# A change to a kernel

A Trainium2 kernel in Tile. Each change is traced through the code before it is run; then its result is given, and at the end why.

## The inputs

The reference program's inputs, by name, type and shape:

~~~text
x: float32 [128, 128, 256]
adj: float32 [128, 128, 128]
L0_gnn_w_se: float32 [3, 256]
L0_gnn_b_se: float32 [3]
L0_gnn_conv1_w: float32 [256, 256, 1]
L0_gnn_bn1_g: float32 [256]
L0_gnn_bn1_b: float32 [256]
L0_gnn_bn1_m: float32 [256]
L0_gnn_bn1_v: float32 [256]
L0_gnn_conv2_w: float32 [256, 256, 17]
L0_gnn_bn2_g: float32 [256]
L0_gnn_bn2_b: float32 [256]
L0_gnn_bn2_m: float32 [256]
L0_gnn_bn2_v: float32 [256]
L0_gnn_w_msg: float32 [256, 256]
L0_gnn_b_msg: float32 [256]
L0_gnn_w_ih: float32 [768, 512]
L0_gnn_b_ih: float32 [768]
L0_gnn_w_hh: float32 [768, 256]
L0_gnn_b_hh: float32 [768]
L1_gnn_W1: float32 [5, 256, 512]
L1_gnn_b1: float32 [5, 512]
L1_gnn_W2: float32 [5, 512, 256]
L1_gnn_b2: float32 [5, 256]
L1_gnn_fusion_w: float32 [5]
~~~

## The kernel

This version passes the check below. Parts that the changes do not touch are left out, as marked.

~~~python
from contextlib import ExitStack
import numpy as np
import concourse.bass as bass
import concourse.tile as tile
from concourse import mybir
from concourse._compat import with_exitstack
FP = mybir.dt.float32
AF = mybir.ActivationFunctionType
ALU = mybir.AluOpType
PSUM = bass.MemoryType.PSUM
DRAM = bass.MemoryType.DRAM
B, N, D = 128, 128, 256
TAPS, PAD = 17, 8
HID = 512
EPS = 1e-5
P = 128
GB = 4
NQ = B // GB
F = 80
OB = F - TAPS + 1
NB = N // OB
BG = P // NB
BQ = BG // GB
NBAT = B // BG
NF = F // 2 - 1
SB = 16
QS = SB // GB
NBLK = B // SB
GROUPS = [list(range(25)), list(range(9)), [0, 9, 10, 11, 12, 13, 14],
          [6, 7, 8, 12, 13, 14], [3, 4, 5, 9, 10, 11]]
NG = len(GROUPS)
SIZES = [len(g) for g in GROUPS]
OFFS = [sum(SIZES[:i]) for i in range(NG)]
NR = sum(SIZES)
NN = 25
RP = 64
WIDE = 32
def _runs():
    out = []
    for g, nodes in enumerate(GROUPS):
        i = 0
        while i < len(nodes):
            j = i
            while j + 1 < len(nodes) and nodes[j + 1] == nodes[j] + 1:
                j += 1
            out.append((OFFS[g] + i, nodes[i], j - i + 1))
            i = j + 1
    return out
# ... lines 49 to 74 left out
def _constants():
    row_node = [n for g in GROUPS for n in g]
    row_group = [i for i, g in enumerate(GROUPS) for _ in g]
    fwd, inv, tap = _fourier()
    parts = {
# ... lines 80 to 97 left out
    for j in range(GB):
        for role, factors in roles.items():
            for ch in range(3):
                k = WIDE * j + 3 * role + ch
                parts["sel"][ch, k] = 1
                parts["emb"][k] = np.array(factors).T.reshape(-1)
    for r, (n, g) in enumerate(zip(row_node, row_group)):
        for s in range(2):
            k = s * RP + r
# ... lines 107 to 115 left out
    at, o = {}, 0
    for name, a in parts.items():
        at[name] = (o, o + a.shape[1])
        o += a.shape[1]
    return np.concatenate(list(parts.values()), 1).astype(np.float32), at
CONSTS, CAT = _constants()
CFIRST = CAT["tap"][1]
VECS = [("bn1_g", 2), ("bn1_b", 2), ("bn1_m", 2), ("bn1_v", 2), ("bn2_g", 2), ("bn2_b", 2),
# ... lines 124 to 128 left out
NVEC = _o
class Lane:
    def __init__(self, programs, ahead=1, weight=1.0):
        self.waiting, self.ahead, self.weight = list(programs), ahead, weight
        self.running = []
        self.done = 0.0
    def fill(self, now):
        while self.waiting and len(self.running) < self.ahead:
            self.running.append([self.waiting.pop(0), now])
        return bool(self.running)
    def first(self):
        return min(self.running, key=lambda r: r[1])
class Order:
    def __init__(self):
        self.now = 0.0
    def run(self, *lanes, until=None):
        for lane in lanes:
            lane.done = 0.0
        while True:
            live = [lane for lane in lanes if lane.fill(self.now)]
            if not live or (until is not None and until not in live):
                return
            live.sort(key=lambda lane: lane.done / lane.weight)
            picks = [(lane, lane.first()) for lane in live]
            lane, r = next((p for p in picks if p[1][1] <= self.now),
                           min(picks, key=lambda p: p[1][1]))
            self.now = max(self.now, r[1])
            step = next(r[0], None)
            if step is None:
                lane.running.remove(r)
                continue
            self.now += step[0]
            lane.done += step[0]
            r[1] = self.now + step[1]
@with_exitstack
def kernel_body(ctx: ExitStack, tc: tile.TileContext, x, adj, consts, vecs, w_se, conv1_w,
                    conv2_w, w_msg, b_msg, w_ih, w_hh, W1, W2, b2, fusion_w, out):
    nc = tc.nc
    ctx.enter_context(tc.manual_schedule())
    dr = ctx.enter_context(tc.tile_pool(name="dr", bufs=1, space=DRAM))
    cp = ctx.enter_context(tc.tile_pool(name="cp", bufs=1))
    wp = ctx.enter_context(tc.tile_pool(name="wp", bufs=1))
    f2 = ctx.enter_context(tc.tile_pool(name="f2", bufs=2))
    pgat = ctx.enter_context(tc.tile_pool(name="pgat", bufs=3, space=PSUM))
    ptmp = ctx.enter_context(tc.tile_pool(name="ptmp", bufs=5, space=PSUM))
    hTd = [dr.tile([P, 2, 512], FP, name=f"hTd{q}") for q in range(NQ)]
    wfd = dr.tile([F, D, D], FP, name="wfd")
    xmd = [dr.tile([P, 2, 512], FP, name=f"xmd{q}") for q in range(NQ)]
    yd = [dr.tile([P, F, D], FP, name=f"yd{b}") for b in range(NBAT)]
    x1d = [dr.tile([SB, WIDE, D], FP, name=f"x1d{b}") for b in range(NBLK)]
    cst = cp.tile([P, CONSTS.shape[1]], FP, name="cst")
    nc.scalar.dma_start(out=cst[:, :CFIRST], in_=consts[:, :CFIRST])
    vec = cp.tile([P, NVEC], FP, name="vec")
    nc.scalar.dma_start(out=vec, in_=vecs)
    def c(name):
        a, b = CAT[name]
        return cst[:, a:b]
    def v(name, i=None):
        a, b = VAT[name]
        return vec[:, a:b] if i is None else vec[:, a + i:a + i + 1]
    ident = c("ident")
    fwd, inv = c("fwd"), c("inv")
    def weight(pool, src, shape, pattern, name, eng, **kw):
        t = pool.tile(shape, FP, name=name)
        eng.dma_start(out=t, in_=src.rearrange(pattern, p=P, **kw))
        return t
    wmsg = wp.tile([P, 2, D], FP, name="wmsg")
    bmsg = cp.tile([P, D], FP, name="bmsg")
    def load_late():
        nc.sync.dma_start(out=wse, in_=w_se.rearrange("(k p) o -> p k o", p=P))
        nc.sync.dma_start(out=cst[:, CFIRST:], in_=consts[:, CFIRST:])
        nc.sync.dma_start(out=wmsg, in_=w_msg.rearrange("(k p) o -> p k o", p=P))
        nc.sync.dma_start(out=bmsg, in_=b_msg.partition_broadcast(P))
    scl, sft = {}, {}
    brz = cp.tile([P, 4], FP, name="brz")
    wse9 = wp.tile([P, 2, WIDE], FP, name="wse9")
    embb = cp.tile([P, 4], FP, name="embb")
    emb = c("emb")
    def moments(src, tag):
        st = f2.tile([P, 4, 6], FP, tag=tag + "st", name="st")
        mv = f2.tile([P, 4, 2], FP, tag=tag + "mv", name="mv")
        rs = f2.tile([P, 4], FP, tag=tag + "rs", name="rs")
        for t in range(4):
            nc.vector.bn_stats(st[:, t], src[:, t])
            nc.vector.bn_aggr(mv[:, t], st[:, t])
        nc.vector.tensor_scalar(rs, mv[:, :, 1], EPS, None, op0=ALU.add)
        nc.gpsimd.tensor_tensor(rs, rs, c("mhalf")[:, :4], ALU.pow)
        return mv, rs
    def normalize(dst, src, mv, rs):
        for t in range(4):
            nc.vector.tensor_scalar(dst[:, t], src[:, t], mv[:, t, 0:1], rs[:, t:t + 1],
                                    op0=ALU.subtract, op1=ALU.mult)
    def fold():
        s = cp.tile([P, 4], FP, name="s_bn")
        t = cp.tile([P, 4], FP, name="t_bn")
        for i, bn in enumerate(("bn1", "bn2")):
            scl[bn], sft[bn] = s[:, 2 * i:2 * i + 2], t[:, 2 * i:2 * i + 2]
            nc.vector.tensor_scalar(scl[bn], v(bn + "_v"), EPS, None, op0=ALU.add)
        nc.gpsimd.tensor_tensor(s, s, c("mhalf")[:, :4], ALU.pow)
        MOM[0] = moments(XA[0], "a")
# ... lines 229 to 232 left out
        prow = ptmp.tile([P, 4, P], FP, tag="tmp", name="prow")
        wide = tw.tile([P, 4, P], FP, tag="wide", name="wide", bufs=1)
        for i, a in enumerate((scl["bn1"][:, 0:1], scl["bn1"][:, 1:2], sft["bn1"][:, 0:1],
                               sft["bn1"][:, 1:2])):
            nc.vector.tensor_copy(wide[:, i], a.to_broadcast([P, P]))
# ... lines 238 to 243 left out
    def fold_gates():
        wrz, wn, whn = LATE["wrz"], LATE["wn"], LATE["whn"]
        x_in = w_ih.rearrange("(a k p) o -> k p a o", a=2, k=2)
        for slot, (i, k) in ((0, (0, 0)), (1, (0, 1)), (3, (1, 1)), (4, (1, 0))):
            nc.sync.dma_start(out=wrz[:, slot, 0],
                              in_=w_hh[k * P:(k + 1) * P, i * D:(i + 1) * D])
            nc.sync.dma_start(out=wrz[:, slot, 1:], in_=x_in[k, :, :, i * D:(i + 1) * D])
            nc.sync.dma_start(out=wn[:, slot],
                              in_=x_in[k, :, :, 2 * D + i * P:2 * D + (i + 1) * P])
            yield 0.0, 8.0
        nc.sync.dma_start(out=whn, in_=w_hh[:, 2 * D:].rearrange("(k p) o -> p k o", p=P))
        for w in (wrz, wn):
            for dst, a, b, op in ((6, 0, 4, ALU.subtract), (4, 4, 3, ALU.add),
                                  (5, 4, 0, ALU.subtract), (2, 1, 5, ALU.subtract)):
                nc.gpsimd.tensor_tensor(w[:, dst], w[:, a], w[:, b], op)
                yield 0.0, 5.0
            nc.gpsimd.tensor_scalar(w[:, 3], w[:, 3], -1.0, None, op0=ALU.mult)
            yield 0.0, 5.0
    def fold_embedding():
        nc.vector.memset(wse9, 0.0)
        for role in range(3):
            nc.vector.tensor_copy(wse9[:, :, 3 * role:3 * role + 3], wse[:, :, :3])
        pbs = ptmp.tile([P, 512], FP, tag="tmp", name="pbs")
        nc.tensor.matmul(pbs[:, :1], c("sel"), v("b_se"), start=True, stop=True)
        bse = cp.tile([P, 1], FP, name="bse")
        nc.vector.tensor_copy(bse, pbs[:, :1])
        nc.vector.scalar_tensor_tensor(embb, emb[:, 4:8], bse, emb[:, 8:12],
                                       op0=ALU.mult, op1=ALU.add)
        yield 1.5, 0.0
    lab, turn = ExitStack(), []
    xf = lab.enter_context(tc.tile_pool(name="xf", bufs=1, side="right"))
    X = xf.tile([P, 2, F, P], FP, name="X")
    c1w = xf.tile([P, 2, D], FP, name="c1w")
    brow = xf.tile([P, D], FP, name="brow")
    LATE, XA, MOM = {}, {}, {}
    A_DONE, B_DONE, G_DONE, C_DONE = set(), set(), {-1}, set()
    def take_turn(name, bufs, **kw):
        while turn:
            turn.pop().close()
        turn.append(ExitStack())
        LATE[name] = turn[-1].enter_context(
            tc.tile_pool(name=name, bufs=bufs, side="right", **kw))
    def load_x(t, q):
        for j in range(GB):
            nc.sync.dma_start(out=t[j * WIDE:(j + 1) * WIDE],
                              in_=x[q * GB + j].rearrange("(t n) c -> n t c", n=WIDE))
    def load_xa(q):
        if q not in XA:
            XA[q] = LATE["ab"].tile([P, 4, D], FP, tag="xa", name=f"xa{q}", bufs=4)
            load_x(XA[q], q)
    def stage_a(q):
        ab = LATE["ab"]
        for n in range(q, min(q + 3, (q // BQ + 1) * BQ)):
            if n not in XA:
                load_xa(n)
                if n == q:
                    yield 0.0, 6.0
        if q not in MOM:
            MOM[q] = moments(XA[q], "a")
            yield 0.0, 3.0
            normalize(XA[q], XA[q], *MOM[q])
            yield 0.0, 2.0
        xn = XA[q]
        hT = ab.tile([P, 2, 512], FP, tag="hTa", name=f"hTa{q}")
        for cc in range(2):
            ph = ptmp.tile([P, 4, GB, WIDE], FP, tag="tmp", name=f"ph{q}_{cc}")
            for t in range(4):
                nc.tensor.transpose(ph[:, t].rearrange("p j n -> p (j n)"),
                                    xn[:, t, cc * P:(cc + 1) * P], ident)
            nc.scalar.activation(
                hT[:, cc].rearrange("p (j t n) -> p t j n", j=GB, t=4), ph, AF.Relu)
        yield 0.9, 2.4
        nc.gpsimd.dma_start(out=hTd[q], in_=hT)
        h1 = ab.tile([P, GB, D], FP, tag="h1", name=f"h1{q}")
        for h in range(2):
            pc = ptmp.tile([P, 2, D], FP, tag="tmp", name=f"pc{q}_{h}")
            for i in range(2):
                for k in range(2):
                    nc.tensor.matmul(pc[:, i], hT[:, k, (2 * h + i) * N:(2 * h + i + 1) * N],
                                     c1w[:, k], start=(k == 0), stop=(k == 1))
            s = slice(2 * h, 2 * h + 2)
            nc.vector.tensor_tensor(h1[:, s], pc, brow[:, None, :].to_broadcast([P, 2, D]),
                                    ALU.add)
            nc.scalar.activation(h1[:, s], h1[:, s], AF.Relu)
            yield 1.75, 2.0 * h
        for h in range(2):
            for k in range(2):
                pf = ptmp.tile([P, 2, D], FP, tag="tmp", name=f"pf{q}_{k}_{h}")
                for i in range(2):
                    nc.tensor.matmul(pf[:, i, :F * NB], h1[:, 2 * h + i, k * P:(k + 1) * P],
                                     fwd, start=True, stop=True)
                g0 = (q % BQ * GB + 2 * h) * NB
                dst = X[:, k, :, g0:g0 + 2 * NB].rearrange("p f (g b) -> p f g b", b=NB)
                src = pf[:, :, :F * NB].rearrange("p g (f b) -> p f g b", b=NB)
                if (k, h) == (0, 0):
                    nc.vector.tensor_copy(dst, src)
                else:
                    nc.scalar.activation(dst, src, AF.Copy)
            yield 1.1, 0.0
        A_DONE.add(q)
    mid = ExitStack()
    tw = mid.enter_context(tc.tile_pool(name="tw", bufs=2))
    wse = tw.tile([P, 2, 67], FP, tag="wse", name="wse", bufs=1)
    wts = []
    def load_taps(n, *engines):
        wt = tw.tile([P, 16, D], FP, tag="wt", name=f"wt{n}")
        src = conv2_w.rearrange("(r n i) t o -> n t r i o", r=4, n=4)[n]
        for r in range(4):
            engines[r % len(engines)].dma_start(out=wt[32 * r:32 * r + 16], in_=src[:16, r])
        engines[0].dma_start(out=wt[16::32], in_=src[16])
        wts.append(wt)
    def tap_weights():
        yield 0.0, 0.0
        for n in range(4):
            if n:
                if n < 3:
                    load_taps(n + 1, nc.sync, nc.gpsimd)
                if n == 1:
                    load_late()
            for m in range(8):
                if m % 2 == 0:
                    ws = tw.tile([P, 4, 4, D], FP, tag="ws", name=f"ws{n}_{m}")
                pws = [(pgat if r < 3 else ptmp).tile([P, 2, D], FP, tag="gat" if r < 3 else "tmp",
                                                      name=f"pw{n}_{m}_{r}") for r in range(4)]
                for r in range(4):
                    rows = slice(32 * r, 32 * r + TAPS)
                    nc.tensor.matmul(pws[r][:F], c("tap")[rows], wts[n][rows, 2 * m:2 * m + 2],
                                     start=True, stop=True)
                i = m % 2 * 2
                for r in range(4):
                    if r < 2 or (r == 2 and m % 2):
                        nc.scalar.activation(ws[:F, r, i:i + 2], pws[r][:F], AF.Copy)
                    else:
                        nc.vector.tensor_copy(ws[:F, r, i:i + 2], pws[r][:F])
                yield 0.9, 2.2
                if m % 2:
                    for r in range(4):
                        i0 = 64 * r + 16 * n + 2 * (m - 1)
                        nc.gpsimd.dma_start(out=wfd[:, i0:i0 + 4], in_=ws[:F, r])
        yield from fold_embedding()
        mid.close()
        wg = ctx.enter_context(tc.tile_pool(name="wg", bufs=1, reuse_waits="tile"))
        LATE["wrz"] = wg.tile([P, 7, 3, D], FP, name="wrz")
        LATE["wn"] = wg.tile([P, 7, 2, P], FP, name="wn")
        LATE["whn"] = wg.tile([P, 2, D], FP, name="whn")
        LATE["io"] = ctx.enter_context(tc.tile_pool(name="io", bufs=2, reuse_waits="tile"))
        LATE["fr"] = ctx.enter_context(tc.tile_pool(name="fr", bufs=1, reuse_waits="tile"))
    def stage_b(bat):
        while "wrz" not in LATE:
            yield 0.0, 0.5
        if bat == 0:
            yield 0.0, 10.0
        WF, xf = {}, LATE["xw"]
        def load_w(f):
            w = WF[f] = xf.tile([P, 2, 3, D], FP, tag="wf", name=f"wf{bat}_{f}", bufs=4)
            for k in range(2):
                nc.sync.dma_start(out=w[:, k, :2], in_=wfd[f::NF + 1, k * P:(k + 1) * P]
                                  .rearrange("s p o -> p s o"))
        XS = {}
        def add(f):
            XS[f] = xf.tile([P, 2, P], FP, tag="xs", name=f"xs{bat}_{f}", bufs=2)
            nc.gpsimd.tensor_tensor(XS[f], X[:, :, 2 * f], X[:, :, 2 * f + 1], ALU.add)
            nc.gpsimd.tensor_tensor(WF[f][:, :, 2], WF[f][:, :, 0], WF[f][:, :, 1], ALU.add)
        def product(ps, xk, f, s):
            for k in range(2):
                nc.tensor.matmul(ps, xk(k), WF[f][:, k, s], start=(k == 0), stop=(k == 1))
        for f in range(3):
            load_w(f)
        yield 0.0, 5.0
        late = None
        for f in range(NF + 1):
            if f + 3 <= NF:
                load_w(f + 3)
            if f < NF:
                add(f + 1)
            y = xf.tile([P, 2, D], FP, tag="y", name=f"y{bat}_{f}")
            pa = pgat.tile([P, 2, D], FP, tag="gat", name=f"pa{bat}_{f}")
            for s in range(2):
                product(pa[:, s], lambda k: X[:, k, 2 * f + (s if f == 0 else 1 - s)], f, s)
            if f == 0:
                nc.vector.tensor_copy(y, pa)
            else:
                pb = ptmp.tile([P, D], FP, tag="tmp", name=f"pb{bat}_{f}")
                xs = XS.pop(f)
                product(pb, lambda k: xs[:, k], f, 2)
                kk = xf.tile([P, D], FP, tag="kk", name=f"kk{bat}_{f}", bufs=2)
                nc.scalar.activation(kk, pb, AF.Copy)
                nc.vector.scalar_tensor_tensor(y, pa, 2.0, kk[:, None].to_broadcast([P, 2, D]),
                                               op0=ALU.mult, op1=ALU.subtract)
            WF.pop(f)
            if late is not None:
                nc.gpsimd.dma_start(out=yd[bat][:, 2 * f - 2:2 * f], in_=late)
            late = y
            yield 1.7 if f == 0 else 2.6, 1.0
        nc.gpsimd.dma_start(out=yd[bat][:, F - 2:F], in_=late)
        B_DONE.add(bat)
    IN, IN2, X1 = {}, {}, {}
    def load_n(q):
        hT = LATE["io"].tile([P, 2, 512], FP, tag="hT", name=f"hT{q}")
        nc.sync.dma_start(out=hT, in_=hTd[q])
        ad = LATE["io"].tile([P, GB, N], FP, tag="adj", name=f"adj{q}")
        nc.sync.dma_start(out=ad, in_=adj[q * GB:(q + 1) * GB].rearrange("b n m -> n b m"))
        return hT, ad
    TH, HT, TM = {}, {}, {}
    def sums(name, q, x, bufs=1):
        t = LATE["co"].tile([P, 4, D], FP, tag=name, name=f"{name}{q}", bufs=bufs)
        nc.vector.tensor_sub(t[:, 0], x[:, 0, D:], x[:, 0, :D])
        nc.vector.tensor_sub(t[:, 1], x[:, 1, D:], t[:, 0])
        nc.vector.tensor_sub(t[:, 2], x[:, 1, D:], x[:, 0, D:])
        nc.vector.tensor_sub(t[:, 3], t[:, 1], x[:, 1, :D])
        return t
    def load_yt(q, h):
        if q < NQ:
            IN2[q, h] = LATE["co"].tile([F, GB, D], FP, tag="yt", name=f"yt{q}_{h}", bufs=2)
            x0 = (q % BQ * 2 + h) * GB
            nc.sync.dma_start(out=IN2[q, h],
                              in_=yd[q // BQ][x0:x0 + GB].rearrange("x f c -> f x c"))
    def neighbours(q, hT, ad, xm):
        pse = ptmp.tile([P, 512], FP, tag="tmp", name=f"pse{q}")
        for k in range(2):
            for j in range(GB):
                nc.tensor.matmul(pse[j * WIDE:(j + 1) * WIDE, :N], wse9[:, k],
                                 hT[:, k, j * N:(j + 1) * N], start=(k == 0), stop=(k == 1))
        ef = LATE["fr"].tile([P, 4, N], FP, tag="ef", name=f"ef{q}")
        for i in range(4):
            if i % 2 == 0:
                nc.vector.tensor_scalar(ef[:, i], pse[:, :N], emb[:, i:i + 1], embb[:, i:i + 1],
                                        op0=ALU.mult, op1=ALU.add)
            else:
                nc.scalar.activation(ef[:, i], pse[:, :N], AF.Identity, scale=emb[:, i:i + 1],
                                     bias=embb[:, i:i + 1])
        lr = LATE["fr"].tile([P, 2, N], FP, tag="lr", name=f"lr{q}")
        nc.vector.tensor_tensor(lr, ef[:, 0::2], ef[:, 1::2], ALU.mult)
        yield 0.5, 0.0
        msgs = []
        for h in range(2):
            pm = ptmp.tile([P, 2, D], FP, tag="tmp", name=f"pm{q}_{h}")
            for i in range(2):
                j = 2 * h + i
                for k in range(2):
                    nc.tensor.matmul(pm[:, i], hT[:, k, j * N:(j + 1) * N], wmsg[:, k],
                                     start=(k == 0), stop=(k == 1))
            msg = LATE["fr"].tile([P, 2, D], FP, tag=f"msg{h}", name=f"msg{q}_{h}")
            nc.vector.tensor_tensor(msg, pm, bmsg[:, None, :].to_broadcast([P, 2, D]), ALU.add)
            nc.scalar.activation(msg, msg, AF.Relu)
            msgs.append(msg)
            yield 1.75, 0.0
        pds = [ptmp.tile([P, 2, N], FP, tag="tmp", name=f"pd{q}_{j}") for j in range(GB)]
        aT = LATE["fr"].tile([P, GB, N], FP, tag="aT", name=f"aT{q}")
        for j in range(GB):
            rows = slice(j * WIDE, (j + 1) * WIDE)
            nc.tensor.matmul(pds[j][:, 0], lr[rows, 0], lr[rows, 1], start=True, stop=True)
        for j in range(GB):
            nc.tensor.transpose(pds[j][:, 1], ad[:, j], ident)
        for j in range(GB):
            nc.scalar.activation(aT[:, j], pds[j][:, 0], AF.Exp)
            nc.vector.tensor_mul(aT[:, j], aT[:, j], pds[j][:, 1])
        yield 0.9, 3.0
        for h in range(2):
            px = ptmp.tile([P, 2, 2, N], FP, tag="tmp", name=f"px{q}_{h}")
            for i in range(2):
                for dc in range(2):
                    nc.tensor.matmul(px[:, dc, i], msgs[h][:, i, dc * P:(dc + 1) * P],
                                     aT[:, 2 * h + i], start=True, stop=True)
            nc.vector.tensor_copy(xm[:, :, h * 256:(h + 1) * 256],
                                  px.rearrange("p d i n -> p d (i n)"))
            yield 0.9, 0.0
    def early(q):
        while q not in A_DONE:
            yield 0.0, 0.5
        if q not in IN:
            IN[q] = load_n(q)
            yield 0.0, 6.0
        hT, ad = IN.pop(q)
        if q + 1 < NQ and q + 1 in A_DONE:
            IN[q + 1] = load_n(q + 1)
        xm = LATE["fr"].tile([P, 2, 512], FP, tag="xnmp", name=f"xnmp{q}", bufs=2)
        yield from neighbours(q, hT, ad, xm)
        nc.gpsimd.dma_start(out=xmd[q], in_=xm)
    def stage_n(q):
        hT = LATE["io"].tile([P, 2, 512], FP, tag="hT", name=f"hTc{q}")
        nc.sync.dma_start(out=hT, in_=hTd[q])
        xm = LATE["fr"].tile([P, 2, 512], FP, tag="xnmp", name=f"xms{q}", bufs=2)
        nc.sync.dma_start(out=xm, in_=xmd[q])
        yield 0.0, 7.0
        HT[q] = hT
        TM[q] = sums("tm", q, xm, bufs=2)
        IN[q] = hT, xm
    def stage_c(q):
        while not (q - 1 in G_DONE and q in IN):
            yield 0.0, 0.5
        (hT, xm), tm = IN.pop(q), TM.pop(q)
        if (q, 0) not in IN2:
            load_yt(q, 0)
            load_yt(q, 1)
            yield 0.0, 6.0
        fr = LATE["co"]
        th = TH.pop(q) if q in TH else sums("th", q, hT)
        xi = fr.tile([P, GB, D], FP, tag="tc", name=f"xi{q}")
        for h in range(2):
            yt = IN2.pop((q, h))
            pi = ptmp.tile([P, 2, D], FP, tag="tmp", name=f"pi{q}_{h}")
            for b in range(2):
# ... lines 547 to 551 left out
        xc = fr.tile([P, 2, 512], FP, tag="xc", name=f"xc{q}")
        def turn_back():
            for h in range(2):
                s = slice(h * D, (h + 1) * D)
                pc = ptmp.tile([P, 2, D], FP, tag="tmp", name=f"pc{q}_{h}")
                for co in range(2):
                    for i in range(2):
                        nc.tensor.transpose(pc[:, co, i * P:(i + 1) * P],
                                            xi[:, 2 * h + i, co * P:(co + 1) * P], ident)
                for co in range(2):
                    nc.vector.scalar_tensor_tensor(xc[:, co, s], pc[:, co],
                                                   scl["bn2"][:, co:co + 1], hT[:, co, s],
                                                   op0=ALU.mult, op1=ALU.add)
                    nc.scalar.activation(xc[:, co, s], xc[:, co, s], AF.Relu,
                                         bias=sft["bn2"][:, co:co + 1])
        wrz, wn, whn = LATE["wrz"], LATE["wn"], LATE["whn"]
        def factor(i, x, t):
            return ((x[:, 0, :D], x[:, 1, :D], x[:, 1, D:])[i] if i < 3
                    else t[:, (3, 0, 1, 2)[i - 3]])
        def part(ps, w, i, xs, first, last):
            n = [(m, o) for o in xs for m in range(w.shape[3] // P)]
            for j, (m, (k, x, t)) in enumerate(n):
                nc.tensor.matmul(ps[:, m], w[:, i, k, m * P:(m + 1) * P], factor(i, x, t),
                                 start=first and j == 0, stop=last and j == len(n) - 1)
        def product(w, i, xs):
            ps = bank(w, i)
            part(ps, w, i, xs, True, True)
            return ps
        def bank(w, i):
            return pgat.tile([P, w.shape[3] // P, D], FP, tag="gat", name=f"p{w.shape[3]}{q}_{i}")
        def sigmoid(dst, src, b):
            for m in range(2):
                nc.scalar.activation(dst[:, m], src[:, m], AF.Sigmoid, bias=brz[:, b + m:b + m + 1])
        xs = [(0, hT, None), (2, xm, None), (1, xc, None)]
        r = fr.tile([P, 2, 512], FP, tag="r", name=f"r{q}")
        u2 = fr.tile([P, 2, D], FP, tag="u2", name=f"u2{q}")
        u3 = fr.tile([P, 2, D], FP, tag="u3", name=f"u3{q}")
# ... lines 589 to 605 left out
        yield 0.87, 0.0
        xs = [(0, hT, th), (2, xm, tm), (1, xc, tcs)]
        nc.vector.tensor_tensor(u2, u2, product(wrz, 5, xs), ALU.add)
        nc.vector.tensor_add(r2, r2, u2)
# ... lines 610 to 613 left out
        yield 2.6, 0.0
        while q and q - 1 not in C_DONE:
            yield 0.0, 0.5
        z = fr.tile([P, 2, 512], FP, tag="z", name=f"z{q}")
# ... lines 618 to 622 left out
        xt = fr.tile([P, 4, D], FP, tag="xt", name=f"xt{q}")
# ... lines 624 to 627 left out
        for dc in range(2):
            pg = pgat.tile([P, 512], FP, tag="gat", name=f"pg{q}_{dc}")
            for k in range(2):
                nc.tensor.matmul(pg, whn[:, k, dc * P:(dc + 1) * P], hT[:, k],
                                 start=(k == 0), stop=(k == 1))
            nc.vector.scalar_tensor_tensor(r[:, dc], pg, v("b_hh", 4 + dc), r[:, dc],
                                           op0=ALU.add, op1=ALU.mult)
            if dc and q + 1 in HT:
                TH[q + 1] = sums("th", q + 1, HT.pop(q + 1))
            yield 1.75, 0.0
        xs = [(1, xm, tm), (0, xc, tcs)]
        u2 = fr.tile([P, 2, D], FP, tag="u2", name=f"v2{q}")
        u3 = fr.tile([P, 1, D], FP, tag="u3", name=f"v3{q}")
# ... lines 641 to 661 left out
        for dc in (1, 0):
            nc.scalar.activation(r[:, dc], r[:, dc], AF.Tanh, bias=v("b_ih", 4 + dc))
            d = fr.tile([P, 512], FP, tag=f"u{2 + dc}", name=f"d{q}_{dc}")
            nc.gpsimd.tensor_sub(d, hT[:, dc], r[:, dc])
            nc.gpsimd.tensor_mul(d, d, z[:, dc])
            pat = "p (j t n) -> p t j n"
# ... lines 668 to 671 left out
        yield 0.87, 11.0
        direct = X1.get(q // QS)
        for h in range(2):
            po = ptmp.tile([P, 2, D], FP, tag="tmp", name=f"po{q}_{h}")
            for i in range(2):
                t = 2 * h + i
                for dc in (1, 0):
                    nc.tensor.transpose(po[:, i, dc * P:(dc + 1) * P],
                                        z[:, dc, t * P:(t + 1) * P], ident)
            if h == 0 and direct is not None:
                nc.vector.tensor_add(direct[:, q % QS], xt[:, 0], po[:, 0])
                nc.vector.tensor_add(xt[:, 1], xt[:, 1], po[:, 1])
            else:
                nc.vector.tensor_add(xt[:, 2 * h:2 * h + 2], xt[:, 2 * h:2 * h + 2], po)
        yield 0.9, 1.5
        for j in range(GB):
            rows = xt[j * WIDE:(j + 1) * WIDE]
            g = q * GB + j
            if direct is None:
                nc.gpsimd.dma_start(out=x1d[g // SB][g % SB], in_=rows[:, 0])
            nc.gpsimd.dma_start(out=out[g, WIDE:].rearrange("(t n) c -> n t c", n=WIDE),
                                in_=rows[:, 1:4])
        C_DONE.add(q)
    S, B1_DONE, P_DONE, Y_DONE = {}, set(), set(), set()
    def setup_1():
        pool = S["pool"] = ctx.enter_context(
            tc.tile_pool(name="l1", bufs=1, side="right", reuse_waits="tile"))
        S["pool2"] = ctx.enter_context(
            tc.tile_pool(name="l2", bufs=2, side="right", reuse_waits="tile"))
        b2s = pool.tile([NG, D], FP, name="b2s")
        nc.sync.dma_start(out=b2s, in_=b2)
        fus = pool.tile([P, NG], FP, name="fus")
        nc.sync.dma_start(out=fus, in_=fusion_w.partition_broadcast(P))
        for n in range(2):
            load_w1(n)
        S["w2"] = weight(pool, W2, [P, 5, 4, D], "g (k p) o -> p g k o", "w2", nc.sync)
        S["ac"] = [pool.tile([P, SB // 2, RP], FP, name=f"ac{i}") for i in range(2)]
        r4 = S["r4"] = [pool.tile([P, QS, GB, NR], FP, name=f"r4{i}") for i in range(2)]
        S["yz"] = pool.tile([P, 2, SB, RP], FP, name="yz")
        S["b1"] = pool.tile([NN, SB, RP], FP, name="b1")
        for t in (*r4, S["yz"], S["b1"]):
            nc.gpsimd.memset(t, 0.0)
        yield 0.0, 12.0
        fmx = pool.tile([P, 1], FP, name="fmx")
        nc.vector.reduce_max(fmx, fus, axis=mybir.AxisListType.X)
        nc.vector.tensor_scalar(fus, fus, fmx, None, op0=ALU.subtract)
        nc.scalar.activation(fus, fus, AF.Exp)
        fsm = pool.tile([P, 1], FP, name="fsm")
        nc.vector.reduce_sum(fsm, fus, axis=mybir.AxisListType.X)
        nc.vector.reciprocal(fsm, fsm)
        nc.vector.tensor_scalar(fus, fus, fsm, None, op0=ALU.mult)
        nc.vector.tensor_mul(fus, fus, c("grp"))
        wrow = pool.tile([P, 1], FP, name="wrow")
        nc.vector.reduce_sum(wrow, fus, axis=mybir.AxisListType.X)
        s2w = S["s2w"] = pool.tile([P, 2 * WIDE], FP, name="s2w")
        nc.vector.tensor_scalar(s2w, c("s2"), wrow, None, op0=ALU.mult)
        b2row = S["b2row"] = pool.tile([P, D], FP, name="b2row")
        pb2 = ptmp.tile([P, 512], FP, tag="tmp", name="pb2")
        nc.tensor.matmul(pb2[:, :D], c("grpt")[:NG], b2s, start=True, stop=True)
        nc.vector.tensor_copy(b2row, pb2[:, :D])
        last = NBLK - 1
        X1[last] = S["pool2"].tile([P, QS, D], FP, tag="x1l", name=f"x1_{last}", bufs=1)
        P_DONE.add(-1)
        B1_DONE.add(-1)
        Y_DONE.add(-1)
        yield 0.5, 0.0
    def load_w1(n):
        if n < NBLK * NG:
            S["w1", n] = S["pool"].tile([P, 2, HID], FP, tag="w1", name=f"w1_{n}", bufs=2)
            nc.sync.dma_start(out=S["w1", n], in_=W1[n % NG].rearrange("(k p) o -> p k o", p=P))
    def rows_of_x(blk, wait=True):
        ready = all(q in C_DONE for q in range(blk * QS, (blk + 1) * QS))
        if blk in S or not (wait or ready and blk - 1 in Y_DONE):
            return
        while not (all(q in C_DONE for q in range(blk * QS, (blk + 1) * QS))
                   and blk - 1 in Y_DONE):
            yield 0.0, 0.5
        if blk not in X1:
            load_x1(blk)
            yield 0.0, 6.0
        pool2 = S["pool2"]
        x1h = S[blk] = pool2.tile([P, QS, D], FP, tag="x1h", name=f"x1h{blk}", bufs=1)
        normalize(x1h, X1[blk], *moments(X1[blk], "b"))
        nc.gpsimd.tensor_scalar(x1h, x1h, 0.0, None, op0=ALU.max)
        yield 0.0, 8.0 if wait else 0.0
    def load_x1(blk):
        X1[blk] = S["pool2"].tile([P, QS, D], FP, tag="x1", name=f"x1_{blk}")
        for j in range(GB):
            nc.sync.dma_start(out=X1[blk][j * WIDE:(j + 1) * WIDE],
                              in_=x1d[blk].rearrange("(q j) n c -> j n q c", j=GB)[j])
    def prepare(blk):
        while not (blk - 1 in P_DONE and blk - 2 in {-2, *B1_DONE}):
            yield 0.0, 1.0
        pool, pool2, b1 = S["pool"], S["pool2"], S["b1"]
        ac, r4 = S["ac"][blk % 2], S["r4"][blk % 2]
        aj = pool2.tile([NN, SB, NN], FP, tag="aj", name=f"aj{blk}")
        nc.sync.dma_start(out=aj, in_=adj[blk * SB:(blk + 1) * SB, :NN, :NN]
                          .rearrange("b n m -> n b m"))
        if blk not in X1 and all(q in C_DONE for q in range(blk * QS, (blk + 1) * QS)):
            load_x1(blk)
        yield 0.0, 4.0
        for r, n, w in _runs():
            nc.gpsimd.tensor_tensor(b1[:, :, r:r + w], aj[:, :, n:n + w],
                                    ident[:NN, None, n:n + w].to_broadcast([NN, SB, w]),
                                    ALU.add)
        dg = pool2.tile([NN, SB, NG], FP, tag="dg", name=f"dg{blk}")
# ... lines 778 to 781 left out
        pa = ptmp.tile([P, SB // 2, RP], FP, tag="tmp", name=f"pa{blk}")
        for p in range(SB // 2):
            nc.tensor.matmul(pa[:, p], b1[:, 2 * p:2 * p + 2, :].rearrange("n s r -> n (s r)"),
                             c("et")[:NN, :RP], start=True, stop=True)
        nc.vector.tensor_mul(ac, pa, c("same")[:, None, :].to_broadcast([P, SB // 2, RP]))
        pdg = ptmp.tile([P, SB // 2, 2, NG], FP, tag="tmp", name=f"pdg{blk}")
        nc.tensor.matmul(pdg.rearrange("p a s g -> p (a s g)"), c("et")[:NN],
                         dg.rearrange("n b g -> n (b g)"), start=True, stop=True)
        dsel = pool.tile([P, SB // 2, 2 * NG], FP, tag="dsel", name=f"dsel{blk}")
        nc.vector.tensor_mul(dsel, pdg.rearrange("p a s g -> p a (s g)"),
                             c("sgrp")[:, None, :].to_broadcast([P, SB // 2, 2 * NG]))
        dm = pool.tile([P, SB // 2], FP, tag="dm", name=f"dm{blk}")
        zo = pool.tile([P, SB // 2], FP, tag="zo", name=f"zo{blk}")
        nc.vector.reduce_sum(dm, dsel, axis=mybir.AxisListType.X)
        nc.vector.tensor_scalar(zo, dm, 0.0, None, op0=ALU.is_equal)
        nc.vector.tensor_add(dm, zo, dm)
        nc.gpsimd.tensor_tensor(dm, dm, c("mhalf"), ALU.pow)
# ... lines 799 to 801 left out
        yield from rows_of_x(blk, wait=False)
        dd = pool.tile([P, SB // 2, RP], FP, tag="dd", name=f"dd{blk}")
        nc.vector.tensor_mul(dd, c("diag")[:, None, :].to_broadcast([P, SB // 2, RP]),
                             dm[:, :, None].to_broadcast([P, SB // 2, RP]))
        nc.vector.tensor_mul(ac, ac, dm[:, :, None].to_broadcast([P, SB // 2, RP]))
        yield 0.0, 6.0
        pg = ptmp.tile([P, SB // 2, RP], FP, tag="tmp", name=f"pg{blk}")
# ... lines 809 to 811 left out
        pr4 = ptmp.tile([P, QS, 2, RP], FP, tag="tmp", name=f"pr4{blk}")
# ... lines 813 to 820 left out
    def block(blk):
        while not (blk in P_DONE and blk - 1 in B1_DONE):
            yield 0.0, 0.5
        pool, yz, b2row, s2w = S["pool"], S["yz"], S["b2row"], S["s2w"]
        w2, ac, r4 = S["w2"], S["ac"][blk % 2], S["r4"][blk % 2]
        x1, x1h = X1.pop(blk), S.pop(blk)
        for q in range(QS):
            py = ptmp.tile([P, 2, GB, NR], FP, tag="tmp", name=f"py{blk}_{q}")
# ... lines 829 to 832 left out
            nc.scalar.activation(yz[:, 1, q * GB:(q + 1) * GB, :NR], py[:, 1], AF.Copy)
            yield 0.75, 0.0 if q < QS - 1 else 2.4
        Y_DONE.add(blk)
        hs = {}
        def first(g):
            n, o = SIZES[g], OFFS[g]
            w1 = S.pop(("w1", blk * NG + g))
            hh = hs[g] = pool.tile([P, 4, SB, n], FP, tag="hh0" if g == 0 else "hh",
                                   name=f"hh{blk}_{g}", bufs=1 if g == 0 else 2)
            for m in range(4):
                ph = ptmp.tile([P, SB, n], FP, tag="tmp", name=f"ph1{blk}_{g}_{m}")
                for k in range(2):
                    nc.tensor.matmul(ph, w1[:, k, m * P:(m + 1) * P],
                                     yz[:, k, :, o:o + n], start=(k == 0), stop=(k == 1))
                nc.scalar.activation(hh[:, m], ph, AF.Relu, bias=v("b1", g * 4 + m))
        def second(g):
            n, o = SIZES[g], OFFS[g]
            for cc in range(2):
                pz = ptmp.tile([P, SB, n], FP, tag="tmp", name=f"pz1{blk}_{g}_{cc}")
                for m in range(4):
                    nc.tensor.matmul(pz, w2[:, g, m, cc * P:(cc + 1) * P], hs[g][:, m],
                                     start=(m == 0), stop=(m == 3))
                nc.vector.tensor_copy(yz[:, cc, :, o:o + n], pz)
        for g in range(NG + 1):
            if g < NG:
                first(g)
                yield 5.5 if g == 0 else 1.95, 0.0
            if g:
                second(g - 1)
                yield 5.5 if g == 1 else 1.95, 0.0 if g < NG else 1.0
            if g < NG:
                load_w1(blk * NG + g + 2)
        zts = {}
        def turn(q):
            pz = ptmp.tile([P, 2, D], FP, tag="tmp", name=f"pzt{blk}_{q}")
            for a in range(2):
                for cc in range(2):
                    b0 = q * GB + 2 * a
                    nc.tensor.transpose(
                        pz[:, a, cc * P:(cc + 1) * P],
                        yz[:, cc, b0:b0 + 2, :].rearrange("p s r -> p (s r)"), ident)
            zt = zts[q] = pool.tile([P, 2, D], FP, tag="zt", name=f"zt{blk}_{q}", bufs=3)
            nc.scalar.activation(zt, pz, AF.Copy)
        def gather(q):
            zt = zts[q]
            pg2 = ptmp.tile([P, 2, D], FP, tag="tmp", name=f"pg2{blk}_{q}")
            for a in range(2):
                for s in range(2):
                    rows = slice(s * RP, (s + 1) * RP)
                    nc.tensor.matmul(pg2[rows, a], ac[rows, 2 * q + a], zt[rows, a],
                                     start=True, stop=True)
            nc.vector.tensor_tensor(zt, pg2, b2row[:, None, :].to_broadcast([P, 2, D]), ALU.add)
            nc.scalar.activation(zt, zt, AF.Relu)
        def fuse(q):
            zt = zts.pop(q)
            pf = ptmp.tile([P, D], FP, tag="tmp", name=f"pfu{blk}_{q}")
            for a in range(2):
                nc.tensor.matmul(pf[a * 2 * WIDE:(a + 1) * 2 * WIDE], s2w, zt[:, a],
                                 start=True, stop=True)
            nc.vector.tensor_add(x1[:, q], x1[:, q], pf)
# ... lines 893 to 898 left out
        for j in range(GB):
            nc.gpsimd.dma_start(
                out=out[blk * SB:(blk + 1) * SB, :WIDE].rearrange("(q j) n c -> j n q c", j=GB)[j],
                in_=x1[j * WIDE:(j + 1) * WIDE])
    order = Order()
    take_turn("ab", 2)
    load_xa(0)
    load_taps(0, nc.sync, nc.gpsimd, nc.scalar)
    nc.scalar.dma_start(out=c1w, in_=conv1_w.rearrange("(k p) o -> p k o", p=P))
    load_xa(1)
    fold()
    load_taps(1, nc.sync, nc.gpsimd)
    beside = Lane([tap_weights()] + [early(q) for q in range(NQ)])
    gates = Lane([fold_gates()], weight=0.5)
    for bat, (during_a, during_b) in enumerate(((0.66, 0.6), (0.4, 1.0))):
        if bat:
            take_turn("ab", 2, reuse_waits="tile")
        begin = Lane([stage_a(q) for q in range(bat * BQ, (bat + 1) * BQ)], ahead=2)
        beside.weight = during_a
        order.run(begin, beside, *[gates] * bat, until=begin)
        take_turn("xw", 3, reuse_waits="tile")
        products = Lane([stage_b(bat)])
        beside.weight = during_b
        order.run(products, beside, *[gates] * bat, until=None if bat else products)
    turn.pop().close()
    lab.close()
    LATE["co"] = ctx.enter_context(tc.tile_pool(name="co", bufs=1, reuse_waits="tile"))
    groups = Lane([stage(q) for q in range(NQ) for stage in (stage_n, stage_c)], ahead=2)
    second = [setup_1()] + [part(blk) for blk in range(NBLK) for part in (prepare, block)]
    order.run(groups, Lane(second, ahead=2, weight=0.36))
def _columns(a):
    return a.reshape(-1, P).T
def kernel(**inputs):
    import concourse.bacc as _bacc
    from concourse.bass_utils import run_bass_kernel_spmd as _run
    i0 = {k[len("L0_gnn_"):]: np.asarray(a) for k, a in inputs.items() if k.startswith("L0_gnn_")}
    i1 = {k[len("L1_gnn_"):]: np.asarray(a) for k, a in inputs.items() if k.startswith("L1_gnn_")}
    w_se = np.zeros((D, 67), np.float32)
    vecs = np.zeros((P, NVEC), np.float32)
    for n, _ in VECS:
        a, b = VAT[n]
        if n == "b_se":
            for k in (0, 32, 64):
                vecs[k:k + 3, a] = i0[n]
                w_se[:, k:k + 3] = i0["w_se"].T
        else:
            vecs[:, a:b] = _columns((i0[n] if n in i0 else i1[n]).reshape(-1))
    arrays = {
        "x": np.asarray(inputs["x"]), "adj": np.asarray(inputs["adj"]), "consts": CONSTS,
        "vecs": vecs, "w_se": w_se, "conv1_w": i0["conv1_w"][:, :, 0].T,
        "conv2_w": i0["conv2_w"].transpose(1, 2, 0), "w_msg": i0["w_msg"].T, "b_msg": i0["b_msg"],
        "w_ih": i0["w_ih"].T, "w_hh": i0["w_hh"].T, "W1": i1["W1"], "W2": i1["W2"],
        "b2": i1["b2"], "fusion_w": i1["fusion_w"],
    }
    arrays = {f"in_{k}": np.ascontiguousarray(a) for k, a in arrays.items()}
    nc = _bacc.Bacc("TRN2", target_bir_lowering=False, num_devices=1)
    args = [nc.dram_tensor(k, a.shape, mybir.dt.from_np(a.dtype), kind="ExternalInput").ap()
            for k, a in arrays.items()]
    args.append(nc.dram_tensor("out", (B, N, D), FP, kind="ExternalOutput").ap())
    with tile.TileContext(nc) as tc:
        kernel_body(tc, *args)
    r = _run(nc, [arrays], core_ids=[0])
    return r.results[0]["out"]
~~~

## The check

Each version is built for the chip and then run in the instruction-level simulator with its race detector on. The run must end, and the outputs must be finite and agree with the reference within bounds. A version can fail by a data race, a semaphore race, a deadlock, NaN or inf, wrong values, a read of memory that it has not written, or a refusal by the build. The simulator fills memory that was never written with NaN and refuses most reads of bytes that still belong to an earlier tile. Tile gives a tile its slot at its first write; tiles of one tag take their slots in the order in which the code first writes them, while other ready work may be reordered; a deadlock over slots is found when the kernel is built.

## Change 1, to the kernel above

~~~diff
--- before.py
+++ after.py
@@ -159,6 +159,9 @@
                 continue
             self.now += step[0]
             lane.done += step[0]
+            if not step[0] and len(live) > 1:
+                lane.done = max(lane.done, lane.weight * min(other.done / other.weight
+                                                             for other in live if other is not lane))
             r[1] = self.now + step[1]
 @with_exitstack
 def kernel_body(ctx: ExitStack, tc: tile.TileContext, x, adj, consts, vecs, w_se, conv1_w,
@@ -205,9 +208,9 @@
     embb = cp.tile([P, 4], FP, name="embb")
     emb = c("emb")
     def moments(src, tag):
-        st = f2.tile([P, 4, 6], FP, tag=tag + "st", name="st")
-        mv = f2.tile([P, 4, 2], FP, tag=tag + "mv", name="mv")
-        rs = f2.tile([P, 4], FP, tag=tag + "rs", name="rs")
+        st = f2.tile([P, 4, 6], FP, tag=tag + "st", name="st", bufs=4)
+        mv = f2.tile([P, 4, 2], FP, tag=tag + "mv", name="mv", bufs=4)
+        rs = f2.tile([P, 4], FP, tag=tag + "rs", name="rs", bufs=4)
         for t in range(4):
             nc.vector.bn_stats(st[:, t], src[:, t])
             nc.vector.bn_aggr(mv[:, t], st[:, t])
@@ -293,7 +296,7 @@
             load_x(XA[q], q)
     def stage_a(q):
         ab = LATE["ab"]
-        for n in range(q, min(q + 3, (q // BQ + 1) * BQ)):
+        for n in range(q, min(q + 2, (q // BQ + 1) * BQ)):
             if n not in XA:
                 load_xa(n)
                 if n == q:
@@ -303,6 +306,8 @@
             yield 0.0, 3.0
             normalize(XA[q], XA[q], *MOM[q])
             yield 0.0, 2.0
+        while q - 2 >= q // BQ * BQ and q - 2 not in A_DONE:
+            yield 0.0, 0.5
         xn = XA[q]
         hT = ab.tile([P, 2, 512], FP, tag="hTa", name=f"hTa{q}")
         for cc in range(2):
@@ -341,7 +346,7 @@
                     nc.scalar.activation(dst, src, AF.Copy)
             yield 1.1, 0.0
         A_DONE.add(q)
-    mid = ExitStack()
+    mid, near = ExitStack(), ExitStack()
     tw = mid.enter_context(tc.tile_pool(name="tw", bufs=2))
     wse = tw.tile([P, 2, 67], FP, tag="wse", name="wse", bufs=1)
     wts = []
@@ -386,8 +391,8 @@
         LATE["wrz"] = wg.tile([P, 7, 3, D], FP, name="wrz")
         LATE["wn"] = wg.tile([P, 7, 2, P], FP, name="wn")
         LATE["whn"] = wg.tile([P, 2, D], FP, name="whn")
-        LATE["io"] = ctx.enter_context(tc.tile_pool(name="io", bufs=2, reuse_waits="tile"))
-        LATE["fr"] = ctx.enter_context(tc.tile_pool(name="fr", bufs=1, reuse_waits="tile"))
+        LATE["io"] = near.enter_context(tc.tile_pool(name="io", bufs=2, reuse_waits="tile"))
+        LATE["fr"] = near.enter_context(tc.tile_pool(name="fr", bufs=1, reuse_waits="tile"))
     def stage_b(bat):
         while "wrz" not in LATE:
             yield 0.0, 0.5
@@ -437,7 +442,7 @@
             yield 1.7 if f == 0 else 2.6, 1.0
         nc.gpsimd.dma_start(out=yd[bat][:, F - 2:F], in_=late)
         B_DONE.add(bat)
-    IN, IN2, X1 = {}, {}, {}
+    EN, IN, IN2, X1, E_DONE = {}, {}, {}, {}, set()
     def load_n(q):
         hT = LATE["io"].tile([P, 2, 512], FP, tag="hT", name=f"hT{q}")
         nc.sync.dma_start(out=hT, in_=hTd[q])
@@ -511,19 +516,20 @@
     def early(q):
         while q not in A_DONE:
             yield 0.0, 0.5
-        if q not in IN:
-            IN[q] = load_n(q)
+        if q not in EN:
+            EN[q] = load_n(q)
             yield 0.0, 6.0
-        hT, ad = IN.pop(q)
+        hT, ad = EN.pop(q)
         if q + 1 < NQ and q + 1 in A_DONE:
-            IN[q + 1] = load_n(q + 1)
+            EN[q + 1] = load_n(q + 1)
         xm = LATE["fr"].tile([P, 2, 512], FP, tag="xnmp", name=f"xnmp{q}", bufs=2)
         yield from neighbours(q, hT, ad, xm)
         nc.gpsimd.dma_start(out=xmd[q], in_=xm)
+        E_DONE.add(q)
     def stage_n(q):
-        hT = LATE["io"].tile([P, 2, 512], FP, tag="hT", name=f"hTc{q}")
+        hT = LATE["co"].tile([P, 2, 512], FP, tag="hT", name=f"hTc{q}", bufs=2)
         nc.sync.dma_start(out=hT, in_=hTd[q])
-        xm = LATE["fr"].tile([P, 2, 512], FP, tag="xnmp", name=f"xms{q}", bufs=2)
+        xm = LATE["co"].tile([P, 2, 512], FP, tag="xm", name=f"xm{q}", bufs=2)
         nc.sync.dma_start(out=xm, in_=xmd[q])
         yield 0.0, 7.0
         HT[q] = hT
@@ -694,10 +700,13 @@
         C_DONE.add(q)
     S, B1_DONE, P_DONE, Y_DONE = {}, set(), set(), set()
     def setup_1():
+        while len(E_DONE) < NQ:
+            yield 0.0, 1.0
+        near.close()
         pool = S["pool"] = ctx.enter_context(
-            tc.tile_pool(name="l1", bufs=1, side="right", reuse_waits="tile"))
+            tc.tile_pool(name="l1", bufs=1, reuse_waits="tile"))
         S["pool2"] = ctx.enter_context(
-            tc.tile_pool(name="l2", bufs=2, side="right", reuse_waits="tile"))
+            tc.tile_pool(name="l2", bufs=2, reuse_waits="tile"))
         b2s = pool.tile([NG, D], FP, name="b2s")
         nc.sync.dma_start(out=b2s, in_=b2)
         fus = pool.tile([P, NG], FP, name="fus")
@@ -910,22 +919,23 @@
     load_taps(1, nc.sync, nc.gpsimd)
     beside = Lane([tap_weights()] + [early(q) for q in range(NQ)])
     gates = Lane([fold_gates()], weight=0.5)
-    for bat, (during_a, during_b) in enumerate(((0.66, 0.6), (0.4, 1.0))):
+    for bat, (during_a, during_b) in enumerate(((0.66, 0.5), (0.2, 0.65))):
         if bat:
             take_turn("ab", 2, reuse_waits="tile")
-        begin = Lane([stage_a(q) for q in range(bat * BQ, (bat + 1) * BQ)], ahead=2)
+        begin = Lane([stage_a(q) for q in range(bat * BQ, (bat + 1) * BQ)], ahead=3)
         beside.weight = during_a
         order.run(begin, beside, *[gates] * bat, until=begin)
         take_turn("xw", 3, reuse_waits="tile")
         products = Lane([stage_b(bat)])
         beside.weight = during_b
-        order.run(products, beside, *[gates] * bat, until=None if bat else products)
+        order.run(products, beside, *[gates] * bat, until=products)
     turn.pop().close()
     lab.close()
-    LATE["co"] = ctx.enter_context(tc.tile_pool(name="co", bufs=1, reuse_waits="tile"))
+    LATE["co"] = ctx.enter_context(tc.tile_pool(name="co", bufs=1, side="right", reuse_waits="tile"))
     groups = Lane([stage(q) for q in range(NQ) for stage in (stage_n, stage_c)], ahead=2)
     second = [setup_1()] + [part(blk) for blk in range(NBLK) for part in (prepare, block)]
-    order.run(groups, Lane(second, ahead=2, weight=0.36))
+    beside.weight = 0.5
+    order.run(groups, beside, Lane(second, ahead=2, weight=0.36))
 def _columns(a):
     return a.reshape(-1, P).T
 def kernel(**inputs):
~~~

### Trace

1. The hunks, in order.
 - `Order.run`: a zero-cost step lifts its lane's `done` to the least of the other live lanes.
 - `moments`: tags `st`, `mv`, `rs` go to `bufs=4`.
 - `stage_a`: looks ahead by one load instead of two. A wait for `q - 2 in A_DONE` stands before the `hTa` tile. The lane's `ahead` goes to 3.
 - `near`: a new stack for pools `io` and `fr`.
 - `early` uses `EN` and fills `E_DONE`. `stage_n` takes `hT` and `xm` from `co`.
 - `setup_1` waits for all `E_DONE`, closes `near`, and opens `l1` and `l2` on the left side.
 - The driver: new weights, `until=products` for both batches, `co` on the right, and `beside` added to the last run.

2. Constants: OB = 64, NB = 2, BG = 64, BQ = 16, NQ = 32, QS = 4, NBLK = 8, NF = 39.

3. Can a slot of `xa` (4 buffers) be asked for while its old tile still has readers to be emitted? First trips of batch 0: `load_xa(0)` and `load_xa(1)` run before the lanes. Stage 0 finds both. Stage 1 loads 2 and stage 2 loads 3, so slots 0..3 are full. Stage 3 starts only when a stage leaves the lane, and then loads 4 into slot 0. This is right only if stage 0 leaves first. Stages take the same list of costs and delays, and `first()` takes the smallest ready time, so a stage that started its steps earlier stays earlier. The new line `while q - 2 >= q // BQ * BQ and q - 2 not in A_DONE` also holds stage 2 ahead of its transposes. Middle trip: with 5, 6, 7 running, loads reach 8, whose slot is that of 4, already done. Batch 1: stages 16, 17, 18 each find their own tile missing and load 16, 17, 18. Then 18 resumes and loads 19, so four tiles fill four slots. Last trip: stage 31 has the range cut at 32, so no load. Closed.

4. `hTa` and `h1` have two buffers with three stages running. Stage q writes `hTa` only after q-2 is in `A_DONE`, where all its readers have been emitted. Stage 19 needs at least 5 units of delay (3 and 2) before its wait, while stage 18 polls every 0.5, so the first writes keep the order 18, 19. The `moments` tiles have at most three users ahead of `normalize`, against four buffers.

5. Does the fairness line loop for ever or starve a lane? A polling step has a delay of 0.5 or 1.0, so its ready time moves on and `self.now` follows the smallest ready time. With one live lane the line is skipped. A lift to the minimum only brings a waiter level with the others, so it is still picked. No endless loop shows.

6. `until=products` in batch 1 lets the run end with `gates` unfinished, and `gates` is not in the last run. Is `fold_gates` done by then? It has 4 steps of delay 8 and 10 of delay 5, about 82 units, at no cost. Batch 1's `stage_a` alone costs 16 × (0.9 + 3.5 + 2.2) = 105.6, and `stage_b` adds 1.7 + 39 × 2.6 = 103. The lane gets its turn whenever ready, being lifted only to a tie. `wrz`, `wn` and `whn` are therefore complete before `stage_c` reads them.

7. The new hazard: `stage_n(q)` reads `xmd[q]` and has no test of `E_DONE`. Could it be emitted before `early(q)` writes `xmd[q]`, so that it reads bytes never written? One `early` costs 0.5 + 3.5 + 0.9 + 1.8 = 6.7. In batch 0's products, at weight 0.5, about 51 units give roughly 7 earlies. Batch 1 gives 0.2 × 105 + 0.65 × 103 = 88, about 13 more. Some 20 are done when the last run starts, and in any case far more than the first two that `stage_n(0)` and `stage_n(1)` need. After that `beside` has weight 0.5, so one early per about 13 units of `groups`. The printed yields of `stage_c` alone exceed that: 0.87 + 2.6 + 3.5 + 0.87 + 1.8 = 9.6 of cost, with 11 + 1.5 of delay, and further steps lie in left-out lines. `groups` begins 20 behind, so it cannot catch the remaining 12. The order rests on the schedule and not on a wait, but the schedule is deterministic and has wide room. Since the write comes first in emission, the DRAM tile's dependency orders the DMA pair. The Trainium skill says that two DMAs are ordered only by waiting on the first one's completion semaphore, and that wait is generated from this dependency.

8. `X1[7]` is made in `setup_1`, and `direct = X1.get(q // QS)` must see it before q = 28. The 12 remaining earlies take about 80 units of `beside`, about 160 of `groups`, hence around q = 6 to 12. `setup_1` then needs 12 more. It lands well ahead of 28.

9. `prepare(0)` starts beside `setup_1` because `ahead=2`. It polls until `-1 in P_DONE`, which `setup_1` adds last, so `S["pool"]` exists.

10. Pool nesting. The left side holds `cp`, `wp`, `f2`, `wg`, `io`, `fr`. `near.close()` removes `fr`, then `io`, the top two, since `ab`, `xw`, `xf` and `co` are on the right. `l1` and `l2` then go above `wg`. The right side has `xf` and the turn pool closed before `co` opens. At the time of `near.close()` every `early` has emitted its last instruction, so no tile of the closed pools is used later. `stage_n` no longer names `io` or `fr`. `reuse_waits="tile"` makes the first writes of `l1` wait for those tiles, and nothing early depends on `l1`, so no cycle arises.

11. Space. In the last phase with `l1`, the change removes `io` (12288) and `fr` (17408) and adds `hT` and `xm` to `co` (16384), a net drop of 13312 bytes a partition. Before `near` closes, `l1` is absent, and `w2` alone is 40960. `f2` grows by about 640 bytes. The full total cannot be formed, since `_constants` is partly left out. The printed peak of `xf` 84992, `xw` 34816 and `tw` about 68120 makes 187928 against roughly 212992, leaving some 25 KB for `cst` and the small tiles.

12. `hT` and `xm` in `co` have two buffers. Tile q+2 is loaded when `stage_n(q+2)` starts, and that needs `stage_c(q)` to have left the lane (n1 done, c1 running, c0 done, then n2). Slot q is free by then.

13. PSUM: every `ptmp` tile of `neighbours` is made and read inside one step, four of five buffers for `pds`. None is held over a yield, so running beside `stage_c` adds no held slot from that side. `block` cannot run until all earlies are done.

14. `EN` and `IN` are now separate, so the test `q in IN` in `stage_c` is met only by `stage_n`'s entry. `EN[q + 1]` is popped by `early(q + 1)`.

15. Weighing: no step leads to a certain fault. The riskiest new access is `nc.sync.dma_start(out=xm, in_=xmd[q])` without an `E_DONE` wait. It closes on the lead of about 20 quads with `beside.weight = 0.5`. The forecast is that the version passes, with doubt left for the schedule and the unseen space total.

Verdict before the run: it passes the check (chance of passing: 80 in 100).

### Result

The version passed the check.

## Why change 1 passed

A near version deadlocked:

~~~text
DeadlockException: Deadlock detected!
Tile mv_3478 (needed by I-3481, InstBNStatsAggregate from kernel.py::216) is waiting for a slot of tag 'amv' of pool 'f2' (bufs=2); all of that tag's slots are held by mv_3447, mv_3460.
Tile xa20_3664 (needed by I-3665, InstDMACopy from kernel.py::291) is waiting for a slot of tag 'xa' of pool 'ab' (bufs=4); all of that tag's slots are held by xa16_3386, xa17_3391, xa18_3396, xa19_3472.
If the tiles on a line above must be live at the same time, raise bufs= for their tag or give some of them another tag.
  line 968, in kernel: with tile.TileContext(nc) as tc:
~~~

From that version to this one:

~~~diff
--- before.py
+++ after.py
@@ -209,7 +209,7 @@
     emb = c("emb")
     def moments(src, tag):
-        st = f2.tile([P, 4, 6], FP, tag=tag + "st", name="st")
-        mv = f2.tile([P, 4, 2], FP, tag=tag + "mv", name="mv")
-        rs = f2.tile([P, 4], FP, tag=tag + "rs", name="rs")
+        st = f2.tile([P, 4, 6], FP, tag=tag + "st", name="st", bufs=4)
+        mv = f2.tile([P, 4, 2], FP, tag=tag + "mv", name="mv", bufs=4)
+        rs = f2.tile([P, 4], FP, tag=tag + "rs", name="rs", bufs=4)
         for t in range(4):
             nc.vector.bn_stats(st[:, t], src[:, t])
~~~

The place most likely to break is batch 1 of `stage_a` under `ahead=3`. Stages 16, 17 and 18 each find their own `xa` missing, load it and `yield 0.0, 6.0` together. They then resume in turn: each calls `moments` and yields `0.0, 3.0` before its `normalize`. Three sets of moments are therefore written before the first `normalize` is emitted.

The rule comes from the message and from the statement of the check: a tile gets its slot at its first write and keeps it until its readers are done. With the pool's two buffers, the third `mv` needs the slot of stage 16's `mv`. The reader of that one, `normalize`, stands later in the vector engine's program, so neither can proceed.

The near version shows this. `mv_3478` waits on `amv (bufs=2)`, held by `mv_3447` and `mv_3460`; these are likely stages 18, 16 and 17, since `xa19`, which stage 18 loads, is numbered between them. The `xa20` line likely follows from the same block. `bufs=4` on `st`, `mv` and `rs` gives three stages room; the message names only `mv`.

In the kernel before the change `ahead=2` allowed two such stages, so two buffers sufficed. In batch 0, `fold` makes `MOM[0]` early, so stage 0 makes none.

On a chip. No chip run of this version is shown, and a pass in the simulator leaves that open.

The trace in hindsight. The forecast was right. Step 4 decided it: "at most three users ahead of `normalize`, against four buffers", in two clauses, without running the yields.

Step 3 is false in "Stages take the same list of costs and delays": stage 0 skips `yield 0.0, 3.0` and `yield 0.0, 2.0`, and stages 16, 17 and 18 add `yield 0.0, 6.0`. The order still holds, since stage 0 only leaves the sooner and those three are delayed alike.

Step 7 is false in "1.8 = 9.6": `yield 0.9, 1.5` stands outside the `h` loop, so the sum is 8.74. It is also false that these yields "exceed that": a lane's share counts cost and not delay, and 8.74 is below about 13. The lead still holds, since 160 units carry `groups` at most about 18 quads, short of the 20 or so that the trace counts as already done.

Step 11: "`w2` alone is 40960" is false; 5 × 4 × 256 × 4 is 20480.

Step 8's "q = 6 to 12" rests on left-out lines; 18 is the bound. The pass settles the space doubt and, for this schedule, the `xmd` order.

To carry over. Under `tc.manual_schedule()`, when more copies of a generator may run at once, count for each tag how many tiles are at one time first written and still without their last reader emitted, across every yield between, and compare that with `bufs`.
